# A change to a kernel

A Trainium2 kernel in Tile. Each change is traced through the code before it is run; then its result is given, and at the end why.

## The inputs

From the reference program:

~~~python
kernel_name = 'mk_gnn_preln_d1_gnn_r8_e1dc40'
_drawn_inputs = setup_inputs
def setup_inputs(seed: int=0):
    np.random.seed(seed)
    _w = jnp.asarray
    def _rec_inputs():
        import jax
        import jax.numpy as jnp
        _gk = jax.random.key(seed)
        x = -0.000202 + 1 * jax.random.normal(jax.random.fold_in(_gk, 1), (12500, 128), jnp.float32)
        src = jax.random.randint(jax.random.fold_in(_gk, 2), (200000,), 0, 12500, jnp.int32)
        dst = jax.random.randint(jax.random.fold_in(_gk, 3), (200000,), 0, 12500, jnp.int32)
        _o = jnp.argsort(dst, stable=True)
        src = src[_o]
        dst = dst[_o]
        edge_attr_128 = -8.16379e-05 + 0.999858 * jax.random.normal(jax.random.fold_in(_gk, 12), (200000, 128), jnp.float32)
        edge_weight = jax.random.uniform(jax.random.fold_in(_gk, 13), (200000,), jnp.float32, 0.0, 0.999998)
        return (x, src, dst, edge_attr_128, edge_weight)
    x, src, dst, edge_attr_128, edge_weight = _rec_inputs()
    def _L0_gnn_setup():
        import jax, jax.numpy as jnp
        import numpy as np
        N_NODES = 6250
        N_EDGES = 100000
        D = 128
        EPS = 1e-12
        key = jax.random.key(seed)
        ks = jax.random.split(key, 12)
        s = 1.0 / np.sqrt(D)
        return {'node_features': jax.random.normal(ks[0], (N_NODES, D), jnp.float32), 'edge_features': jax.random.normal(ks[1], (N_EDGES, D), jnp.float32), 'src': jax.random.randint(ks[2], (N_EDGES,), 0, N_NODES, jnp.int32), 'dst': jax.random.randint(ks[3], (N_EDGES,), 0, N_NODES, jnp.int32), 'edge_weight_raw': jax.random.uniform(ks[4], (N_EDGES,), jnp.float32), 'W_pool': jax.random.normal(ks[5], (D, D), jnp.float32) * s, 'b_pool': jnp.zeros((D,), jnp.float32), 'W1_self': jax.random.normal(ks[6], (D, D), jnp.float32) * s, 'W1_neigh': jax.random.normal(ks[7], (D, D), jnp.float32) * s, 'b1': jnp.zeros((D,), jnp.float32), 'W2_self': jax.random.normal(ks[8], (D, D), jnp.float32) * s, 'W2_neigh': jax.random.normal(ks[9], (D, D), jnp.float32) * s, 'b2': jnp.zeros((D,), jnp.float32)}
    _L0_gnn_all = _L0_gnn_setup()
    _L0_gnn_in = {k: v for k, v in _L0_gnn_all.items() if k in ('W_pool', 'b_pool', 'W1_self', 'W1_neigh', 'b1', 'W2_self', 'W2_neigh', 'b2')}
    del _L0_gnn_all
    return {'x': x, 'src': src, 'dst': dst, 'edge_attr_128': edge_attr_128, 'edge_weight': edge_weight, 'L0_gnn_W_pool': _L0_gnn_in['W_pool'], 'L0_gnn_b_pool': _L0_gnn_in['b_pool'], 'L0_gnn_W1_self': _L0_gnn_in['W1_self'], 'L0_gnn_W1_neigh': _L0_gnn_in['W1_neigh'], 'L0_gnn_b1': _L0_gnn_in['b1'], 'L0_gnn_W2_self': _L0_gnn_in['W2_self'], 'L0_gnn_W2_neigh': _L0_gnn_in['W2_neigh'], 'L0_gnn_b2': _L0_gnn_in['b2']}
def setup_inputs(seed=0):
    import zlib
    import numpy as np
    out = dict(_drawn_inputs(seed))
    spreads = {'L0_gnn_b_pool': (0.0, 0.8), 'L0_gnn_b1': (0.0, 0.8), 'L0_gnn_b2': (0.0, 0.1)}
    factors = {'edge_weight': 8.0, 'L0_gnn_W_pool': 8.0, 'L0_gnn_W1_neigh': 8.0, 'L0_gnn_W2_neigh': 8.0}
    for name, (base, spread) in spreads.items():
        noise = np.random.default_rng([zlib.crc32(name.encode()), seed]).standard_normal(out[name].shape)
        drawn = base * np.exp(spread * noise) if base else spread * noise
        out[name] = jnp.asarray(drawn.astype(out[name].dtype))
    for name, factor in factors.items():
        out[name] = (out[name] * factor).astype(out[name].dtype)
    return out
~~~

## The kernel

This version passes the check below. Parts that the changes do not touch are left out, as marked.

~~~python
from contextlib import ExitStack
import concourse.bass as bass
import concourse.tile as tile
from concourse import mybir
from concourse._compat import with_exitstack
F32 = mybir.dt.float32
BF16 = mybir.dt.bfloat16
I16 = mybir.dt.int16
I32 = mybir.dt.int32
U8 = mybir.dt.uint8
AF = mybir.ActivationFunctionType
OP = mybir.AluOpType
AX = mybir.AxisListType
PSUM = bass.MemoryType.PSUM
DRAM = bass.MemoryType.DRAM
P = 128
D = 128
G = 512
Q = 4
LW = 48
LAG = 4
NEG = -3.0e38
LN_EPS = 1e-5
TINY = 1e-12
PAST = 1 << 20
SLOW_B = 64
BL = 8
XC = 8
FIRST = 17
RING = 8
LATE = 4
EARLY = 3
WIDE = 18
LESS = 3 * WIDE
MID = 14
LEAST = LESS + 4 * MID
TABLES_AT = (8320, 58688)
BURST = 16
HIGH = 1.0e30
KEPT = 4
PAIR = 2
PART = 24
PART_AT = (0, 1, 9, 17)
ADDED = PART_AT[-1] + PART
SCRATCH = 8192
MORE = 3
REST = 256
LONG_REST = 320
@with_exitstack
def gnn_kernel(ctx, tc, x, src, dst, ew, w_pool, b_pool, w1s, w1n, b1, w2s, w2n, b2, out):
    nc = tc.nc
    N = x.shape[0]
    E = src.shape[0]
    HI = -(-N // P)
    NP = HI * P
    NF = N // P
    GF, TAIL = divmod(E, G)
    NG = GF + 1
    NT = -(-NG // P)
    RHO = N * G / E
    assert GF > LESS and NT == 4 and TAIL > 0 and TAIL % Q == 0 and E % SLOW_B == 0 and D == x.shape[1]
    const = ctx.enter_context(tc.tile_pool(name="const", bufs=1))
    dram = ctx.enter_context(tc.tile_pool(name="dram", bufs=1, space=DRAM))
    feat_d = dram.tile([NP, D], F32, name="feat_d")
    h_d = dram.tile([NP, D], F32, name="h_d")
    keep_d = dram.tile([NT * P, G], BF16, name="keep_d")
    s_d = dram.tile([2, NP], F32, name="s_d")
    at_d = dram.tile([2 * NT * P, G], I32, name="at_d")
    one_way, other_way = (const.tile([P, NP + LW], F32, name=f"way_{i}") for i in range(2))
# ... lines 70 to 72 left out
    srcT = const.tile([P, NT, Q, P], I32)
    ewT = const.tile([P, NT, Q, P], F32)
    w2T = const.tile([P, NT, Q, P], F32)
    locT = const.tile([P, NT, Q, P], BF16)
    lastT = const.tile([P, NT, Q // 2, P], F32)
    invT = const.tile([P, NT, Q // 2, P], F32)
    bases = const.tile([1, NT * P], I32)
    unfit = const.tile([1, 1], I32)
    W = {name: const.tile([P, D], F32, name=f"w_{name}") for name in ("pool", "1s", "1n", "2s", "2n")}
    b1_all, b2_all = (const.tile([P, D], F32, name=f"b_{i}") for i in range(2))
    spare = const.tile([P, LONG_REST], F32)
    bp_all = spare[:, :D]
    near_ones = const.tile([P, 3 * P], F32)
    ident = near_ones[:, P:2 * P]
    cols = const.tile([P, 2, LW], F32)
    both = ExitStack()
    rp = both.enter_context(tc.tile_pool(name="rows", bufs=1))
    gp = both.enter_context(tc.tile_pool(name="eg", bufs=1))
    prep = ExitStack()
    wk = prep.enter_context(tc.tile_pool(name="n0", bufs=2))
    ps = prep.enter_context(tc.tile_pool(name="n0p", bufs=2, space=PSUM))
    prep.enter_context(tc.manual_schedule())
    def node_groups():
        for t0 in range(0, HI, Q):
            yield t0, min(Q, HI - t0)
    def rows_of(a, t0, n):
        whole = min(n, NF - t0)
        if whole > 0:
            yield slice(0, whole), P, a[t0 * P:(t0 + whole) * P, :].rearrange("(q p) d -> p q d", p=P)
        if whole < n:
            yield slice(n - 1, n), N - NF * P, a[NF * P:N, :][:, None, :]
    full = [gp.tile([P, Q, D], F32, name=f"gt{k}") for k in range(RING + MORE)]
# ... lines 105 to 112 left out
    def buffer(g, wide):
        if not wide:
            return full[g % len(full)]
        if WIDE <= g < WIDE + 3:
            k = g - WIDE
            return (work(f"f{k}").rearrange("p (q d) -> p q d", d=D) if k < 2 else ewT[:, 1])
        h = g if g < WIDE else g - 3
        if h < LESS:
            return ring[h % WIDE]
        return mid[(h - LESS) % MID] if h < LEAST else full[(h - LEAST) % len(full)]
    dr = rp.tile([P, NT, G + 2], I32)
    er = rp.tile([P, NT, G], F32)
# ... lines 125 to 146 left out
    def runs(a, t0, n, q):
        return a[t0 * P:(t0 + n) * P, :].rearrange("(b p q) d -> p b (q d)", p=P, q=q)
    def in_runs(a, q):
        return a.rearrange("p (b q) d -> p b (q d)", q=q)
    def strided(a, t, n):
        t0 = t - t % n
        return a[:, t0 * P:(t0 + n) * P].rearrange("d (p q) -> d q p", q=n)[:, t % n, :]
    def load_x(t0, n):
        n = min(n, HI - t0)
        k = min(n, NF // Q * Q - t0)
        if k > 0:
            nc.sync.dma_start(in_runs(xs[:, t0:t0 + k, :], Q), runs(x, t0, k, Q))
            t0, n = t0 + k, n - k
        if n:
            for q, p, view in rows_of(x, t0, n):
                nc.sync.dma_start(xs[:p, t0 + q.start:t0 + q.stop, :], view)
# ... lines 163 to 171 left out
    bp_col = rp.tile([P, 1], F32)
    nc.sync.dma_start(bp_col, b_pool[:, None])
    b1_col, b2_col = (rp.tile([P, 1], F32, name=f"b{i}_col") for i in (1, 2))
    ones_w = rp.tile([P, P], F32)
    listed = rp.tile([P, P], I32)
# ... lines 177 to 193 left out
    diff = wk.tile([P, 3 * P], F32, bufs=1)
    nc.gpsimd.iota(diff, pattern=[[1, 3 * P]], base=-P, channel_multiplier=-1,
                   allow_small_or_imprecise_dtypes=True)
# ... lines 197 to 200 left out
    need = rp.tile([P, NT], F32)
    nc.gpsimd.iota(need, pattern=[[P, NT]], base=-LAG, channel_multiplier=1,
                   allow_small_or_imprecise_dtypes=True)
# ... lines 204 to 208 left out
    late_nodes = rp.tile([P, LATE], F32)
    nc.gpsimd.iota(late_nodes, pattern=[[P, LATE]], base=(HI - LATE) * P, channel_multiplier=1,
                   allow_small_or_imprecise_dtypes=True)
    sums = rp.tile([P, NT + 2], F32)
    counts = rp.tile([P, NT + 2], F32)
    heads = rp.tile([P, NT + 2], F32)
    bad = rp.tile([P, NT, 8], F32)
    for tl in (sums, counts, heads):
        nc.vector.memset(tl, 0.0)
    ones_r = rp.tile([P, G], BF16)
    nc.vector.memset(ones_r, 1.0)
    def work(name, n=G, dtype=F32):
        return rp.tile([P, n], dtype, name=f"r_{name}")
    def columns(get, f, n):
        pt = get()
        for j in range(n):
            nc.tensor.transpose(pt[:, j, :], f[:, j * P:(j + 1) * P], ident)
        return pt[:, :n, :]
    def carried(get, a, t, near, wrap, step):
        pe = get()[:, 0, 0:1]
        nc.tensor.matmul(pe, shift[near], a[:, t + 1:t + 2], start=True, stop=False)
        nc.tensor.matmul(pe, shift[wrap], a[:, t + 1 + step:t + 2 + step], start=False, stop=True)
        return pe
    def backwards(a):
        return bass.AP(tensor=a.tensor, offset=a.offset + G - 1, ap=[list(a.ap[0]), [-1, G]])
    def pairs(a):
        return a.rearrange("p (c two) -> p c two", two=2)
    def beside(get, f):
        pt = get().rearrange("p q n -> p (q n)")
        nc.scalar.activation(pt, f, AF.Copy)
        return pt
    def at_pairs(out, f, op):
        nc.vector.tensor_reduce(out, pairs(f), axis=AX.X, op=op)
    def edges1(get, t):
        before, cur, behind = (dr[:, t, i:i + G] for i in range(3))
# ... lines 244 to 276 left out
        first = work("first", 1)
# ... lines 278 to 281 left out
        nc.vector.tensor_tensor_scan(pw, goes, pw, first, op0=OP.mult, op1=OP.add)
# ... lines 283 to 302 left out
        before, cur, behind = (dr[:, t, i:i + G] for i in range(3))
# ... lines 304 to 327 left out
        first = work("first", 1)
# ... lines 329 to 332 left out
        nc.vector.tensor_tensor_scan(pc, goes, pc, first, op0=OP.mult, op1=OP.add)
# ... lines 334 to 337 left out
        pr = get().rearrange("p q n -> p (q n)")
# ... lines 339 to 357 left out
        first = work("first", 1)
# ... lines 359 to 370 left out
        before, cur, behind = (dr[:, t, i:i + G] for i in range(3))
# ... lines 372 to 386 left out
        for j, at in enumerate(PART_AT):
# ... lines 388 to 392 left out
        for j, at in enumerate(PART_AT):
# ... lines 394 to 407 left out
        after = work("after", 1)
# ... lines 409 to 416 left out
    def verdict(get):
        all_bad = work("first", 1)
        nc.vector.tensor_reduce(all_bad, bad, axis=AX.XY, op=OP.max)
        pu = get()[0:1, 0, 0:1]
        nc.tensor.matmul(pu, all_bad, ones_f, start=True, stop=True)
        yield
        nc.vector.tensor_copy(unfit, pu)
    ones_f = rp.tile([P, 1], F32)
    nc.vector.memset(ones_f, 1.0)
    eps = rp.tile([P, 1], F32)
    nc.vector.memset(eps, LN_EPS)
    def pq():
        return ps.tile([P, Q, P], F32, name="pq")
    def sources():
        for t in range(NT):
            f = wk.tile([P, G], F32, name="sf")
# ... lines 433 to 436 left out
            for layer in range(2):
                row = (layer * NT + t) * P
                place = wk.tile([P, G], I32, name="sa")
# ... lines 440 to 442 left out
            yield
    def edges_of(g):
        ne = G if g < GF else TAIL
        return *divmod(g, P), ne, [(j, min(P, ne - j * P)) for j in range(-(-ne // P))]
    def gather(gt, table_d, g, only=None, last=None, besides=()):
        t, r, ne, chunks = edges_of(g)
        limit = {} if last is None else dict(bounds_check=last, oob_is_err=False)
        for j, k in chunks if only is None else chunks[only:only + 1]:
            if any(c.j == j and c.takes(g) for c in besides):
                continue
            nc.gpsimd.indirect_dma_start(
                out=gt[:k, j, :], out_offset=None, in_=table_d[:, :],
                in_offset=bass.IndirectOffsetOnAxis(ap=srcT[:k, t, j, r:r + 1], axis=0), **limit)
            if table_d is not x:
                nc.gpsimd.memset(spare[:, :REST], 0.0)
            elif g > 0:
                nc.gpsimd.memset(spare, 0.0)
        return gt
    gts = {}
    raws = {}
    def raw_stats(r):
        mv = rp.tile([P, Q, 2], F32, name="raw_mv", bufs=3)
        for q in range(Q):
            st = rp.tile([P, 6], F32, name="raw_st", bufs=2)
            nc.vector.bn_stats(st, gts[r][:, q, :])
            nc.vector.bn_aggr(mv[:, q, :], st)
        rstd = rp.tile([P, Q], F32, name="raw_rstd", bufs=3)
        nc.scalar.activation(rstd, mv[:, :, 1], AF.Sqrt, bias=eps)
        raws[r] = mv, rstd
    def raw_scale(r):
        mv, rstd = raws[r]
        nc.vector.reciprocal(rstd, rstd)
        off = rp.tile([P, Q], F32, name="raw_off", bufs=3)
        nc.vector.scalar_tensor_tensor(off, mv[:, :, 0], -1.0, rstd, op0=OP.mult, op1=OP.mult)
        raws[r] = off, rstd
    def raw_norm(r):
        off, rstd = raws.pop(r)
        for q in range(Q):
            nc.scalar.activation(gts[r][:, q, :], gts[r][:, q, :], AF.Relu, bias=off[:, q:q + 1],
                                 scale=rstd[:, q:q + 1])
    def raw_columns(get, r):
        pt = raws[r] = get()
        for q in range(Q):
            nc.tensor.transpose(pt[:, q, :], gts[r][:, q, :], ident)
    def raw_back(r):
        nc.scalar.activation(gts[r], raws.pop(r), AF.Copy)
    def raw_product(get, r):
        pf = raws[r] = get()
        nc.tensor.matmul(pf.rearrange("p q n -> p (q n)"), W["pool"],
                         gts[r].rearrange("p q n -> p (q n)"), start=True, stop=True)
    ends = rp.tile([P, 4], F32)
    signs, zero_high = ends[:, 0:1], ends[:, 2:4]
    def sign_tiles(part):
        for k, v in enumerate((-1.0, 1.0)):
            nc.vector.memset(pairs(part)[:, :, k], v)
        for k, v in enumerate((0.0, HIGH)):
            nc.vector.memset(zero_high[:, k:k + 1], v)
        nc.vector.tensor_tensor(part, ident, part, OP.mult)
        nc.vector.tensor_reduce(signs, part, axis=AX.X, op=OP.add)
# ... lines 502 to 507 left out
    def split_bias():
        hi, mid = (wk.tile([P, D], BF16, name=f"b_{k}", bufs=1) for k in ("hi", "mid"))
        low, acc = (wk.tile([P, D], F32, name=f"b_{k}", bufs=1) for k in ("low", "acc"))
# ... lines 511 to 515 left out
        for k, part in ((1, mid), (2, low)):
            nc.vector.scalar_tensor_tensor(acc, part, ident[:, k:k + 1], acc, op0=OP.mult, op1=OP.add)
        rows = wk.tile([P, Q, D], BF16, name="b_rows", bufs=1)
# ... lines 519 to 521 left out
    def weight_rows(g, w):
        n = edges_of(g)[2]
        ws[g] = w
        nc.sync.dma_start(w[:, :n], ew[None, g * G:g * G + n].to_broadcast([P, n]))
    def keep_rows(g, kt):
        n = min(kt.shape[1], NG - g)
        rows = keep_d[g:g + n, :]
        nc.sync.dma_start(kt[:, :n, :], bass.AP(tensor=rows.tensor, offset=rows.offset,
                                                ap=[[0, P], [G, n], [1, G]]))
        for k in range(n):
            kts[g + k] = kt[:, k, :]
    def clip(g, on_scalar):
        t0, n = groups[g]
        pf = pfs.pop(g)
        fr = wk.tile([P, Q, D], F32, name="fr", bufs=3)
        if on_scalar:
            nc.scalar.activation(fr[:, :n, :], pf[:, :n, :], AF.Relu)
        else:
            nc.vector.tensor_scalar(fr[:, :n, :], pf[:, :n, :], 0.0, None, op0=OP.max)
        nc.sync.dma_start(runs(feat_d, t0, n, n), in_runs(fr[:, :n, :], n))
    for i in range(len(groups) + 3):
        at = [groups[i - k] if 0 <= i - k < len(groups) else None for k in range(3)]
        if at[1]:
# ... lines 545 to 547 left out
            off = wk.tile([P, Q], F32, name="off")
            nc.vector.tensor_tensor(off, offs.pop(i - 1), rstd, OP.mult)
            xn = wk.tile([P, Q, D], F32, name="xn")
            pt = pts[i - 1] = ps.tile([P, Q, P], F32, name="pt")
# ... lines 552 to 559 left out
        if at[0]:
            t0, n = at[0]
            mv = wk.tile([P, Q, 2], F32, name="mv")
            if n < Q:
                nc.vector.memset(mv, 1.0)
            for q in range(n):
                st = wk.tile([P, 6], F32, name="st")
                nc.vector.bn_stats(st, xs[:, t0 + q, :])
                nc.vector.bn_aggr(mv[:, q, :], st)
            rstd = rstds[i] = wk.tile([P, Q], F32, name="rstd")
            nc.scalar.activation(rstd, mv[:, :, 1], AF.Sqrt, bias=eps)
            offs[i] = ps.tile([P, Q], F32, name="neg")
            nc.vector.tensor_scalar(offs[i], mv[:, :, 0], -1.0, None, op0=OP.mult)
        if at[2]:
# ... lines 574 to 576 left out
            pf = pfs[i - 2] = ps.tile([P, Q, D], F32, name="pf")
# ... lines 578 to 588 left out
        if i == 3:
            sign_tiles(wk.tile([P, P], F32, name="signed", bufs=1))
# ... lines 591 to 600 left out
        if i == len(groups) - 1:
            w_first, kt_first = (rp.tile([P, G], F32, name=f"r_f{k}") for k in range(2))
# ... lines 603 to 619 left out
        for _ in steps:
            pass
    prep.close()
    def background():
        for t in range(1, NT):
            yield P * t - 2 * KEPT, edges1, t
        for t in range(NT):
            yield NG, edges2, t
        for t in reversed(range(NT)):
            yield NG, edges3, t
        for t in range(NT):
            yield NG, fitness, t
        yield NG, lambda get, t: verdict(get), 0
    class Columns:
        def __init__(self, engine, copy, ahead_of, table, layer, lists, slot, after, lead, j, every, first, end,
                     even=False, within=8):
            self.engine, self.copy, self.ahead_of = engine, copy, ahead_of
# ... lines 637 to 653 left out
        def takes(self, g):
            return g in self.place
        def column(self, at):
            at = at.with_bounds(min_val=self.at, max_val=self.at + 4 * (N - 1), guaranteed_mod_val=0, out_of_modulus=4)
            return self.table[:, bass.ds(at - self.at, 4)].bitcast(F32)
        def load(self, g, _):
            row = self.layer * NT * P + g
            nc.sync.dma_start(self.lists[self.place[g]], at_d[row:row + 1, self.j * P:(self.j + 1) * P])
            self.ready.add(g)
        def places_of(self, g, r):
            _, self.held[g, r] = nc.values_load_multi_w_load_instructions(
                self.lists[self.place[g]][:, r:r + BURST], [self.engine], min_val=self.at,
                max_val=self.at + 4 * (N - 1),
                skip_runtime_bounds_check_because="sources of edges are nodes, as the gathers have it")
        def fetch(self, g, r):
            if (g, r) not in self.held:
                self.places_of(g, r)
            self.copy(self.slot(g), r, [self.column(at) for at in self.held.pop((g, r))])
            now = next(k for k, o in enumerate(self.order) if o[:2] == (g, r))
            for g2, r2, turn in self.order[now + 1:now + 2]:
                if g2 in self.ready:
                    self.pending = g2, r2
                    if self.ahead_of is not None and (not self.ahead_of or turn == self.order[now][2]):
                        self.ahead()
        def ahead(self):
            if self.pending:
                self.places_of(*self.pending)
                self.pending = None
        def fetch_one(self, i):
            left = self.plan.get(i, [])
            for n, (step, g, r) in enumerate(left):
                if step == self.fetch:
                    del left[n]
                    step(g, r)
                    break
        def turn(self, i, *steps):
            for step, g, r in self.plan.get(i, ()):
                if step in steps:
                    step(g, r)
    def lists_of(k):
        return [listed[at:at + 1, :] for at in (64 * k, 64 * k + 32)]
    def by_scalar(out, in_, **scale):
        nc.scalar.activation(out, in_, AF.Copy, **scale)
    def one_by_one(slot, r, columns_read):
        for e, column in enumerate(columns_read, r):
            by_scalar(slot[:, e:e + 1], column)
    def two_by_two(slot, r, columns_read):
        for e in range(0, BURST, 2):
            nc.vector.scalar_tensor_tensor(slot[:, r + e:r + e + 2], zero_high, columns_read[e],
                                           columns_read[e + 1].to_broadcast([P, 2]),
                                           op0=OP.subtract, op1=OP.min)
    def pairs_of(g):
        t, r, ne, _ = edges_of(g)
        return t, r, ne, [(j, min(P, ne // 2 - j * P)) for j in range(-(-ne // (2 * P)))]
    def wide1(t):
        return Q if t < (HI - LATE) // Q * Q else PAIR if t < HI - LATE else 1
    def wide2(t):
        return Q if t < NF // Q * Q else 1
    def turns(wide, behind, least=0):
        out = {}
        g = i = 0
        for n in range(HI):
            while g < NG - 1 and (g + 1 - LAG) * RHO < (n - n % wide(n) + wide(n)) * P:
                g += 1
            i = max(i + 1, g + behind, least)
            out[i] = n
        return out
    held = {}
    def first_of(g):
        return max(0, int((g - LAG) * RHO) - 1)
    def window_at(engine, g):
        if g % BL == 0 or engine not in held:
            lo = g // BL * BL
            _, held[engine] = nc.values_load_multi_w_load_instructions(
                bases[0:1, lo:min(lo + BL, NG)], [engine], min_val=0, max_val=N - 1,
                skip_runtime_bounds_check_because="destinations of edges are nodes, as the gathers have it")
        return held[engine][g % BL]
    own = {}
    def linear(ps, t, n, nT, self_w, neigh_w, bias=None):
        po = own.pop(t, None)
        if po is None:
            po = ps.tile([P, D], F32, name="pn")
            linear_own(po, t, self_w, n)
        if bias is not None:
            nc.tensor.matmul(po, ident, bias, start=False, stop=False)
        nc.tensor.matmul(po, nT, W[neigh_w], start=False, stop=True)
        return po
    def linear_own(po, t, self_w, n=1):
        nc.tensor.matmul(po, strided(turned_to[self_w], t, n), W[self_w], start=True, stop=False)
    together = {}
    def nodes1(wk, ps, t, nT, store=True):
# ... lines 745 to 747 left out
        r = wk.tile([P, D], F32, name="r", bufs=2)
        nc.vector.tensor_tensor(r, po, b1_all, OP.add)
        yield
        sq = wk.tile([P, D], F32, name="sq", bufs=1)
        ss = wk.tile([P, 1], F32)
# ... lines 753 to 755 left out
        nc.vector.tensor_scalar(ss, ss, TINY, None, op0=OP.max)
# ... lines 757 to 759 left out
        else:
            if t % n == 0:
                together["h"] = wk.tile([P, n, D], F32, name=f"h{n}", bufs=2)
            both_h = together["h"]
            h = both_h[:, t % n, :]
        nc.vector.tensor_scalar(h, r, 0.0, ss, op0=OP.max, op1=OP.mult)
# ... lines 766 to 770 left out
        ph = ps.tile([P, P], F32, name="pn")
# ... lines 772 to 774 left out
    def flat(a):
        return a.rearrange("p q n -> p (q n)")
    def linear_quad(pn, t, agg, self_w, neigh_w):
        c = slice(t * P, (t + Q) * P)
        po = flat(pn())
        nc.tensor.matmul(po, W[self_w], turned_to[self_w][:, c], start=True, stop=False)
        nc.tensor.matmul(po, W[neigh_w], agg[:, c], start=False, stop=True)
        return po
    def quad1(wk, pn, t):
        po = linear_quad(pn, t, agg1, "1s", "1n")
        yield
        sq = wk.tile([P, G], F32, name="sq4", bufs=1)
        hT = wk.tile([P, G], F32, name="hT4", bufs=1)
# ... lines 788 to 790 left out
        ss = flat(pn())
        nc.tensor.matmul(ss, ones_w, sq, start=True, stop=True)
        yield
        nc.scalar.activation(sq, ss, AF.Sqrt)
        yield
        c = slice(t * P, (t + Q) * P)
        nc.vector.tensor_scalar(sq, sq, TINY, None, op0=OP.max)
        nc.vector.reciprocal(sq, sq)
# ... lines 799 to 804 left out
        h = wk.tile([P, G], F32, name="sq4", bufs=1).rearrange("p (q d) -> p q d", d=D)
        nc.scalar.activation(h, ph, AF.Copy)
        nc.sync.dma_start(runs(h_d, t, Q, Q), in_runs(h, Q))
    def quad2(wk, pn, t, xr):
        po = linear_quad(pn, t, agg2, "2s", "2n")
        yield
        oT = wk.tile([P, G], F32, name="oT4", bufs=1)
# ... lines 812 to 817 left out
        o = wk.tile([P, Q, D], F32, name="o4", bufs=2)
        nc.vector.tensor_tensor(o, pt, xr, OP.add)
        nc.sync.dma_start(runs(out, t, Q, Q), in_runs(o, Q))
    def x_rows(wk, t, n, bufs):
        xr = wk.tile([P, n, D], F32, name=f"xr{n}", bufs=bufs)
        if n > 1:
            nc.sync.dma_start(in_runs(xr, n), runs(x, t, n, n))
        else:
            (q, p, view), = rows_of(x, t, 1)
            nc.sync.dma_start(xr[:p], view)
        return xr
    def nodes2(wk, ps, t, n, nT, xr):
# ... lines 830 to 832 left out
        if t % n == 0:
            together["o"] = wk.tile([P, n, D], F32, name=f"o{n}", bufs=2)
# ... lines 835 to 841 left out
    def stages(steps):
        for _ in steps:
            pass
    with tc.manual_schedule(), tc.tile_pool(name="ew", bufs=3) as wk, \
            tc.tile_pool(name="ep", bufs=3, space=PSUM) as ps:
        jobs = [(due, job(lambda: ps.tile([P, Q, P], F32, name="pq", bufs=1), t)) for due, job, t in background()]
        def side_step():
            while jobs:
                due, steps = jobs[0]
                if next(steps, jobs) is jobs:
                    jobs.pop(0)
                elif i < due:
                    break
        pms, scs, sels, prs, rws, pas = ({} for _ in range(6))
        bycol = []
        for k, engine, copy, j, every, first in ((0, mybir.EngineType.DVE, two_by_two, 1, 6.5, FIRST + 14), (1, mybir.EngineType.Activation, one_by_one, 3, 8, FIRST + 16),):
            def slot(g, j=j):
                return buffer(g, True)[:, j, :]
            def multiplied(g, _, j=j, slot=slot):
                nc.tensor.matmul(pms[g][:, j * P:(j + 1) * P], W["pool"], slot(g), start=True, stop=True)
            def cut(g, _, k=k, j=j):
                part = pms[g][:, j * P:(j + 1) * P]
                for sign, some in ((1.0, part),) if k else ((-1.0, pairs(part)[:, :, 0]), (1.0, pairs(part)[:, :, 1])):
                    nc.scalar.activation(some, some, AF.Relu, bias=bp_col, scale=sign)
            bycol.append(Columns(engine, copy, k == 0, one_way, 0, lists_of(k), slot,
                                 ((0, multiplied), (0, cut)), 1, j, every, first, NG - 1))
            bycol[-1].multiplied, bycol[-1].cut = multiplied, cut
        two_pr = ps.tile([P, 2, Q // 2, D], F32, bufs=1)
        turn = turns(wide1, 6)
        busy = {}
        def keep_tile():
            return wk.tile([P, KEPT, G], BF16, name="kt", bufs=2)
        def begin_node():
            if i in turn:
                n = turn[i]
                if wide1(n) < Q:
                    st = nodes1(wk, ps, n, strided(agg1, n, wide1(n)))
                    next(st)
                    busy[i + 1, 1] = st
                elif n % Q == 0:
                    st = quad1(wk, pn, n)
                    next(st)
                    for k, at in ((1, 1), (2, 2), (3, 1), (4, 3), (5, 6), (6, 7)):
                        busy[i + k, -at] = st
        def due(k):
            return i - k if 0 <= i - k < NG else None
        def window_copy(g):
            if g is not None:
                at = window_at(mybir.EngineType.Activation, g).with_bounds(
                    min_val=first_of(g), max_val=N - 1, guaranteed_mod_val=0, out_of_modulus=1)
                nc.scalar.activation(agg1[:, bass.ds(at, LW)], pas.pop(g), AF.Copy)
        def node_stage(k):
            if (i, k) in busy:
                st = busy.pop((i, k))
                next(st, None)
                if 0 < k < 5:
                    busy[i + 1, k + 1] = st
            if k > 0:
                node_stage(-k)
        def pq():
            return ps.tile([P, Q, P], F32, name="pq", bufs=1)
        def pn():
            return ps.tile([P, Q, P], F32, name="pn")
        keep_rows(2, keep_tile())
        carry = NEG
        for i in range(max(turn) + 6):
            if i == NG - 8:
                h_late = work("f0")
                early = [er[:, e].rearrange("p (q d) -> p q d", d=D) for e in range(EARLY)]
                nc.vector.memset(er[:, :EARLY], 0.0)
            if i >= NG:
                window_copy(due(5))
            node_stage(5)
            node_stage(-7)
            if i % KEPT == 0 and i and i + 2 < NG:
                keep_rows(i + 2, keep_tile())
            if FIRST <= i < NG:
                gts[i] = gather(buffer(i, True), feat_d, i, besides=bycol)
            if i + 1 < NG:
                weight_rows(i + 1, wk.tile([P, G], F32, name="gs", bufs=2))
            if i < NG:
                pms[i] = ps.tile([P, G], F32, name="pm", bufs=3)
            if i < FIRST:
                if i > 0:
                    nc.scalar.activation(pms[i], raws.pop(i).rearrange("p q n -> p (q n)"), AF.Relu, bias=bp_col)
                if i + 1 < FIRST:
                    raw_columns(pn, i + 1)
                if i + 2 < FIRST:
                    raw_scale(i + 2)
                    raw_norm(i + 2)
                if i + 1 < FIRST:
                    raw_back(i + 1)
            elif i < NG:
                gt = gts.pop(i)
                for c in bycol:
                    c.turn(i, c.multiplied, c.cut)
                for j, k in reversed(edges_of(i)[3]):
                    if any(c.j == j and c.takes(i) for c in bycol):
                        continue
                    nc.tensor.transpose(pms[i][:, j * P:j * P + k], gt[:k, j, :], ident[:k, :k])
            if NG - 2 <= i < NG:
                window_copy(due(5))
            g = due(3)
            if g is not None:
                t, r, ne, chunks = pairs_of(g)
                rws[g] = wk.tile([P, Q // 2, D], F32, name="rows", bufs=2)
                pr = prs.pop(g)
                for j, k in (((slice(0, Q // 2), P),) if ne == G else chunks):
                    nc.scalar.activation(rws[g][:k, j, :], pr[:k, j, :], AF.Copy)
            g = due(1)
            if g is not None:
                ne = edges_of(g)[2]
                kt, pm = kts.pop(g), pms.pop(g)
                nc.vector.tensor_tensor_scan(pm[:, :ne], kt[:, :ne], pm[:, :ne], carry,
                                             op0=OP.add, op1=OP.max)
            picks = []
            if due(3) is not None:
                t, r, _, chunks = pairs_of(due(3))
                sel = sels[due(3)] = wk.tile([P, Q // 2, LW], F32, name="sel", bufs=2)
                picks = [(sel[:k, j, :], k, t, j, r) for j, k in chunks]
            def pick():
                if picks:
                    part, k, t, j, r = picks.pop(0)
                    nc.vector.tensor_scalar(part, cols[:k, 1, :], lastT[:k, t, j, r:r + 1],
                                            invT[:k, t, j, r:r + 1], op0=OP.is_equal, op1=OP.mult)
            for c in bycol[:1]:
                c.ahead()
            pick()
            if g is not None:
                carry = pm[:, ne - 1:ne]
                sc = scs[g] = wk.tile([P, G // 2], F32, name="sc", bufs=2)
                two = pm[:, :ne].rearrange("p (c two) -> p c two", two=2)
                new = kt[:, :ne].bitcast(I16).rearrange("p (c two) -> p c two", two=2)
                nc.vector.tensor_copy(sc[:, :ne // 2], two[:, :, 1])
            pick()
            if g is not None:
                nc.vector.copy_predicated(sc[:, :ne // 2], new[:, :, 1], two[:, :, 0])
            if i < NG:
                n = edges_of(i)[2]
                rows = pms[i] if i else gts[i].rearrange("p q n -> p (q n)")
                nc.vector.tensor_tensor(pms[i][:, :n], rows[:, :n], ws.pop(i)[:, :n], OP.mult)
                gts.pop(i, None)
            node_stage(1)
            node_stage(3)
            node_stage(4)
            node_stage(-6)
            if i < NG - 2:
                begin_node()
            g = due(2)
            if g is not None:
                prs[g] = two_pr[:, g % 2]
                sc = scs.pop(g)
                for j, k in pairs_of(g)[3]:
                    nc.tensor.transpose(prs[g][:k, j, :], sc[:, j * P:j * P + k], ident)
            if i < NG - 2:
                window_copy(due(5))
            g = due(4)
            if g is not None:
                chunks = pairs_of(g)[3]
                pas[g] = ps.tile([P, D], F32, name="pn")[:, :LW]
                rows, sel = rws.pop(g), sels.pop(g)
                for j, k in chunks:
                    nc.tensor.matmul(pas[g], rows[:k, j, :], sel[:k, j, :], start=j == 0,
                                     stop=j == len(chunks) - 1)
            if i >= NG - 2:
                begin_node()
            n = HI - 2 + i - NG
            if n in (HI - 2, HI - 1) and turn.get(i + 5) == n:
                own[n] = ps.tile([P, G], F32, name="pm", bufs=3)[:, :D]
                linear_own(own[n], n, "1s")
            node_stage(2)
            if i + 1 < FIRST:
                raw_product(pq, i + 1)
            if i + 3 < FIRST:
                raw_stats(i + 3)
            if i >= FIRST and i % 3:
                side_step()
            for c in bycol:
                c.turn(i, c.load, c.fetch)
        assert not busy
        i = NG
        side_step()
        for e in range(EARLY):
            gather(early[e], h_d[:(HI - LATE) * P], e, last=(HI - LATE) * P - 1)
    with tc.manual_schedule(), tc.tile_pool(name="ew2", bufs=3) as wk, \
            tc.tile_pool(name="ep2", bufs=2, space=PSUM) as ps:
        place = ps.tile([P, 2, Q, PART], F32, bufs=1)
        hit, iota = place[:, 0], place[:, 1]
        flip = ps.tile([P, 2, P], F32, bufs=1)
        for j, at in enumerate(PART_AT):
            nc.vector.tensor_copy(iota[:, j, :], cols[:, 0, at:at + PART])
        bycol = []
        for k, engine, copy, j, every, first in ((0, mybir.EngineType.DVE, two_by_two, 1, 3, 13), (1, mybir.EngineType.Activation, one_by_one, 2, 8, 15),):
            def slot(g, j=j):
                return buffer(g, False)[:, j, :]
            def turned(g, _, k=k, slot=slot):
                nc.tensor.transpose(flip[:, k], slot(g), ident)
            def back(g, _, k=k, slot=slot):
                by_scalar(slot(g), flip[:, k], **({} if k else {"scale": signs}))
            bycol.append(Columns(engine, copy, False if k else None, other_way, 1, lists_of(k), slot,
                                 ((-2, turned), (0, back)), 4, j, every, first, NG - 5, True, 5))
            bycol[-1].turned, bycol[-1].back = turned, back
        nc.vector.memset(agg2, 0.0)
        ss, pas, xrs = ({} for _ in range(3))
        def places(g):
            t, r, _, _ = edges_of(g)
            nc.vector.tensor_tensor(hit, iota, locT[:, t, :, r:r + 1].to_broadcast([P, Q, PART]), OP.is_equal)
        def weighted(g):
            t, r, _, _ = edges_of(g)
            ss[g] = wk.tile([P, Q, PART], F32, name="s")
            nc.vector.tensor_tensor(ss[g], hit, w2T[:, t, :, r:r + 1].to_broadcast([P, Q, PART]), OP.mult)
        def window_product(g):
            chunks = edges_of(g)[3]
            pas[g] = ps.tile([P, ADDED], F32, name="pa", bufs=3)
            gt, s = gts.pop(g), ss.pop(g)
            for j, k in reversed(chunks):
                nc.tensor.matmul(pas[g][:, PART_AT[j]:PART_AT[j] + PART], gt[:k, j, :], s[:k, j, :],
                                 start=j == len(chunks) - 1, stop=j == 0, skip_group_check=True)
        def window_add(g, at):
            n = ADDED if g < GF else PART_AT[len(edges_of(g)[3]) - 1] + PART
            nc.vector.tensor_tensor(agg2[:, bass.ds(at, n)], pas.pop(g)[:, :n], agg2[:, bass.ds(at, n)], OP.add)
        sbs = []
        for e in range(EARLY):
            sbs.append(wk.tile([P, G], I32, name=f"sb{e}", bufs=1))
            nc.sync.dma_start(sbs[e], src[None, e * G:(e + 1) * G].to_broadcast([P, G]))
        def early_groups():
            for e in range(EARLY):
                one = dr.bitcast(F32)[:, :LATE, :G]
                for k in range(LATE):
                    nc.vector.tensor_scalar(one[:, k, :], sbs[e], late_nodes[:, k:k + 1], None, op0=OP.is_equal)
                    if k % 2:
                        yield
                pl = ps.tile([P, Q, D], F32, name="pl", bufs=1)
# ... lines 1075 to 1077 left out
                                         start=k == 0, stop=k == LATE - 1)
                    yield
                nc.vector.tensor_tensor(early[e], pl, early[e], OP.add)
                places(e)
                weighted(e)
                yield
                gts[e] = early[e]
                window_product(e)
                yield
                _, at = nc.values_load_multi_w_load_instructions(
                    bases[0:1, e:e + 1], [mybir.EngineType.DVE], min_val=0, max_val=N - 1,
                    skip_runtime_bounds_check_because="destinations of edges are nodes, as the gathers have it")
                window_add(e, at[0])
                yield
        turn = turns(wide2, 3, 2 * EARLY * (Q + 6))
        late, quads = None, {}
        def pn():
            return ps.tile([P, Q, P], F32, name="pn")
        def quad_stage(k):
            if (i, k) in quads:
                next(quads.pop((i, k)), None)
        first_groups = early_groups()
        for i in range(max(turn) + 2):
            for c in bycol:
                c.turn(i, c.load)
            if EARLY <= i < NG:
                gts[i] = gather(buffer(i, False), h_d, i, besides=bycol)
                places(i)
            for c in bycol[:1]:
                c.ahead()
                c.fetch_one(i)
            if EARLY <= i < NG:
                weighted(i)
            if i + 4 in turn:
                n = turn[i + 4]
                if n % wide2(n) == 0:
                    xr = x_rows(wk, n, wide2(n), 2)
                xrs[n] = xr
            if late is not None:
                stages(late)
                late = None
            quad_stage(1)
            quad_stage(3)
            for c in bycol[:1]:
                c.ahead()
                c.fetch_one(i)
            if i in turn:
                n, xr = turn[i], xrs.pop(turn[i])
                if wide2(n) < Q:
                    late = nodes2(wk, ps, n, 1, strided(agg2, n, 1), xr)
# ... lines 1128 to 1133 left out
            g = i - 1
            if EARLY <= g < NG:
                window_product(g)
            quad_stage(2)
            if i >= EARLY and i % 2:
                next(first_groups, None)
            if i == NG - 1:
                for n in (HI - 2, HI - 1):
                    own[n] = flip[:, 0] if n % 2 else ps.tile([P, Q, D], F32, name="pl", bufs=1)[:, 0]
                    linear_own(own[n], n, "2s")
            g = i - 2
            if EARLY <= g < NG:
                window_add(g, window_at(mybir.EngineType.DVE, g))
            for c in bycol[:1]:
                c.ahead()
            for c in bycol:
                c.turn(i, c.back)
            for c in bycol:
                c.turn(i, c.turned)
            for c in bycol[1:]:
                c.fetch_one(i)
            for c in bycol:
                c.turn(i, c.fetch)
        assert late is None and not quads
    both.close()
    def each_edge(wk, body):
        with tc.For_i(0, E, SLOW_B) as e0:
            si = wk.tile([1, SLOW_B], I32)
            di = wk.tile([1, SLOW_B], I32)
            wb = wk.tile([P, SLOW_B], F32)
            nc.sync.dma_start(si, src[None, bass.ds(e0, SLOW_B)])
            nc.sync.dma_start(di, dst[None, bass.ds(e0, SLOW_B)])
            nc.sync.dma_start(wb, ew[None, bass.ds(e0, SLOW_B)].to_broadcast([P, SLOW_B]))
            for i in range(SLOW_B):
                s = nc.vector.value_load(si[0:1, i:i + 1], min_val=0, max_val=N - 1)
                d = nc.vector.value_load(di[0:1, i:i + 1], min_val=0, max_val=N - 1)
                body(bass.ds(s, 1), bass.ds(d, 1), wb[:, i:i + 1])
    flag = nc.values_load(unfit[0:1, 0:1], min_val=0, max_val=P)
    with tc.If(flag > 0):
        with tc.tile_pool(name="gt", bufs=1) as tp, tc.tile_pool(name="gw", bufs=2) as wk, \
                tc.tile_pool(name="gp", bufs=2, space=PSUM) as ps:
# ... lines 1175 to 1177 left out
            def count(s, d, w):
                nc.vector.tensor_tensor(acc[:, d], acc[:, d], w, OP.add)
                nc.vector.tensor_scalar(flat[:, d], flat[:, d], 1.0, None, op0=OP.add)
            each_edge(wk, count)
            for t0, n in node_groups():
                c = slice(t0 * P, (t0 + n) * P)
                k = n * P
                s1 = wk.tile([P, Q * P], F32)
                nc.vector.tensor_scalar(s1[:, :k], acc[:, c], TINY, None, op0=OP.max)
                nc.vector.reciprocal(s1[:, :k], s1[:, :k])
                s2 = wk.tile([P, Q * P], F32)
# ... lines 1189 to 1195 left out
            tab = tp.tile([P, NP], F32)
            bp_col = tp.tile([P, 1], F32)
            nc.sync.dma_start(bp_col, b_pool[:, None])
            for t in range(HI):
                (q, p, view), = rows_of(x, t, 1)
                xr = wk.tile([P, D], F32, name="gx")
                nc.vector.memset(xr, 0.0)
                nc.sync.dma_start(xr[:p, :], view[:, 0, :])
                st = wk.tile([P, 6], F32)
                mv = wk.tile([P, 2], F32)
# ... lines 1206 to 1211 left out
                pt = ps.tile([P, P], F32)
                nc.tensor.transpose(pt, xr, ident)
                nc.scalar.activation(h0T[:, t, :], pt, AF.Relu)
            for t0, n in node_groups():
                pf = ps.tile([P, Q * P], F32)
# ... lines 1217 to 1220 left out
            def scaled(i, t, acc):
                sb = wk.tile([P, P], F32)
                nc.sync.dma_start(sb, s_d[i:i + 1, t * P:(t + 1) * P].to_broadcast([P, P]))
                nT = wk.tile([P, P], F32)
                nc.vector.tensor_tensor(nT, acc[:, t * P:(t + 1) * P], sb, OP.mult)
                return nT
            def largest(s, d, w):
                nc.vector.scalar_tensor_tensor(acc[:, d], tab[:, s], w, acc[:, d],
                                               op0=OP.mult, op1=OP.max)
# ... lines 1230 to 1234 left out
            def add(s, d, w):
                nc.vector.scalar_tensor_tensor(sums2[:, d], table2[:, s], w, sums2[:, d],
                                               op0=OP.mult, op1=OP.add)
# ... lines 1238 to 1240 left out
_INS = ["x", "src", "dst", "edge_weight", "L0_gnn_W_pool", "L0_gnn_b_pool", "L0_gnn_W1_self",
        "L0_gnn_W1_neigh", "L0_gnn_b1", "L0_gnn_W2_self", "L0_gnn_W2_neigh", "L0_gnn_b2"]
def build(inputs):
# ... lines 1244 to 1248 left out
    for name in _INS:
        a = np.ascontiguousarray(inputs[name])
        arrays[f"in_{name}"] = a
        args.append(nc.dram_tensor(f"in_{name}", a.shape, mybir.dt.from_np(a.dtype),
                                   kind="ExternalInput").ap())
    args.append(nc.dram_tensor("out", inputs["x"].shape, F32, kind="ExternalOutput").ap())
# ... lines 1255 to 1257 left out
def kernel(**inputs):
    from concourse.bass_utils import run_bass_kernel_spmd
    nc, arrays = build(inputs)
    return run_bass_kernel_spmd(nc, [arrays], core_ids=[0]).results[0]["out"]
~~~

## The check

Each version is built for the chip and then run in the instruction-level simulator with its race detector on. The run must end, and the outputs must be finite and agree with the reference within bounds. A version can fail by a data race, a semaphore race, a deadlock, NaN or inf, wrong values, a read of memory that it has not written, or a refusal by the build. The simulator fills memory that was never written with NaN and refuses most reads of bytes that still belong to an earlier tile. Tile gives a tile its slot at its first write; tiles of one tag take their slots in the order in which the code first writes them, while other ready work may be reordered; a deadlock over slots is found when the kernel is built.

## Change 1, to the kernel above

~~~diff
--- before.py
+++ after.py
@@ -854,7 +854,7 @@
                     break
         pms, scs, sels, prs, rws, pas = ({} for _ in range(6))
         bycol = []
-        for k, engine, copy, j, every, first in ((0, mybir.EngineType.DVE, two_by_two, 1, 6.5, FIRST + 14), (1, mybir.EngineType.Activation, one_by_one, 3, 8, FIRST + 16),):
+        for k, engine, copy, j, every, first in ((0, mybir.EngineType.DVE, two_by_two, 1, 5.25, FIRST + 13), (1, mybir.EngineType.Activation, one_by_one, 3, 5.25, FIRST + 13),):
             def slot(g, j=j):
                 return buffer(g, True)[:, j, :]
             def multiplied(g, _, j=j, slot=slot):
@@ -946,8 +946,8 @@
                 t, r, ne, chunks = pairs_of(g)
                 rws[g] = wk.tile([P, Q // 2, D], F32, name="rows", bufs=2)
                 pr = prs.pop(g)
-                for j, k in (((slice(0, Q // 2), P),) if ne == G else chunks):
-                    nc.scalar.activation(rws[g][:k, j, :], pr[:k, j, :], AF.Copy)
+                for j, k in chunks:
+                    nc.scalar.activation(rws[g][:k, j, :], pr[:k, j, :], AF.Copy, scale=invT[:k, t, j, r:r + 1])
             g = due(1)
             if g is not None:
                 ne = edges_of(g)[2]
@@ -956,16 +956,17 @@
                                              op0=OP.add, op1=OP.max)
             picks = []
             if due(3) is not None:
-                t, r, _, chunks = pairs_of(due(3))
+                t, r, edges, chunks = pairs_of(due(3))
                 sel = sels[due(3)] = wk.tile([P, Q // 2, LW], F32, name="sel", bufs=2)
-                picks = [(sel[:k, j, :], k, t, j, r) for j, k in chunks]
+                whole = ((slice(0, Q // 2), P),)
+                picks = [(sel[:k, j, :], lastT[:k, t, j, r:r + 1]) for j, k in (whole if edges == G else chunks)]
             def pick():
                 if picks:
-                    part, k, t, j, r = picks.pop(0)
-                    nc.vector.tensor_scalar(part, cols[:k, 1, :], lastT[:k, t, j, r:r + 1],
-                                            invT[:k, t, j, r:r + 1], op0=OP.is_equal, op1=OP.mult)
-            for c in bycol[:1]:
-                c.ahead()
+                    part, at = picks.pop(0)
+                    number = cols[:part.shape[0], 1, :]
+                    if len(part.shape) > 2:
+                        number = cols[:, 1:2, :].to_broadcast(list(part.shape))
+                    nc.vector.tensor_tensor(part, number, at.to_broadcast(list(part.shape)), OP.is_equal)
             pick()
             if g is not None:
                 carry = pm[:, ne - 1:ne]
@@ -1025,13 +1026,13 @@
             gather(early[e], h_d[:(HI - LATE) * P], e, last=(HI - LATE) * P - 1)
     with tc.manual_schedule(), tc.tile_pool(name="ew2", bufs=3) as wk, \
             tc.tile_pool(name="ep2", bufs=2, space=PSUM) as ps:
-        place = ps.tile([P, 2, Q, PART], F32, bufs=1)
-        hit, iota = place[:, 0], place[:, 1]
+        hit = ps.tile([P, PAIR, Q, PART], F32, bufs=1)
+        iota = wk.tile([P, 1, Q, PART], F32, bufs=1)
         flip = ps.tile([P, 2, P], F32, bufs=1)
         for j, at in enumerate(PART_AT):
-            nc.vector.tensor_copy(iota[:, j, :], cols[:, 0, at:at + PART])
+            nc.vector.tensor_copy(iota[:, 0, j, :], cols[:, 0, at:at + PART])
         bycol = []
-        for k, engine, copy, j, every, first in ((0, mybir.EngineType.DVE, two_by_two, 1, 3, 13), (1, mybir.EngineType.Activation, one_by_one, 2, 8, 15),):
+        for k, engine, copy, j, every, first in ((0, mybir.EngineType.DVE, two_by_two, 1, 3.5, 13), (1, mybir.EngineType.Activation, one_by_one, 2, 4.75, 14),):
             def slot(g, j=j):
                 return buffer(g, False)[:, j, :]
             def turned(g, _, k=k, slot=slot):
@@ -1043,13 +1044,17 @@
             bycol[-1].turned, bycol[-1].back = turned, back
         nc.vector.memset(agg2, 0.0)
         ss, pas, xrs = ({} for _ in range(3))
-        def places(g):
+        def weights(g, n=PAIR):
             t, r, _, _ = edges_of(g)
-            nc.vector.tensor_tensor(hit, iota, locT[:, t, :, r:r + 1].to_broadcast([P, Q, PART]), OP.is_equal)
-        def weighted(g):
-            t, r, _, _ = edges_of(g)
-            ss[g] = wk.tile([P, Q, PART], F32, name="s")
-            nc.vector.tensor_tensor(ss[g], hit, w2T[:, t, :, r:r + 1].to_broadcast([P, Q, PART]), OP.mult)
+            n = min(n, P - r, NG - g)
+            part = [P, n, Q, PART]
+            def of(a):
+                return a[:, t, :, r:r + n].rearrange("p q n -> p n q")[:, :, :, None].to_broadcast(part)
+            both = wk.tile([P, PAIR, Q, PART], F32, name="s")
+            nc.vector.tensor_tensor(hit[:, :n], iota.to_broadcast(part), of(locT), OP.is_equal)
+            nc.vector.tensor_tensor(both[:, :n], hit[:, :n], of(w2T), OP.mult)
+            for k in range(n):
+                ss[g + k] = both[:, k]
         def window_product(g):
             chunks = edges_of(g)[3]
             pas[g] = ps.tile([P, ADDED], F32, name="pa", bufs=3)
@@ -1078,8 +1083,7 @@
                                          start=k == 0, stop=k == LATE - 1)
                     yield
                 nc.vector.tensor_tensor(early[e], pl, early[e], OP.add)
-                places(e)
-                weighted(e)
+                weights(e, 1)
                 yield
                 gts[e] = early[e]
                 window_product(e)
@@ -1102,12 +1106,11 @@
                 c.turn(i, c.load)
             if EARLY <= i < NG:
                 gts[i] = gather(buffer(i, False), h_d, i, besides=bycol)
-                places(i)
+                if i not in ss:
+                    weights(i)
             for c in bycol[:1]:
                 c.ahead()
                 c.fetch_one(i)
-            if EARLY <= i < NG:
-                weighted(i)
             if i + 4 in turn:
                 n = turn[i + 4]
                 if n % wide2(n) == 0:
~~~

### Trace

1. The hunks, in order.
- H1: first-loop `Columns` arguments become `every` 5.25 and `first` 30 for both engines. This touches `plan`, `place`, `lists_of(k)` and the `buffer(g, True)` slots.
- H2: the `rws` copy goes per chunk and gains `scale=invT[:k, t, j, r:r + 1]`. It reads PSUM `two_pr` and writes tag `rows`.
- H3: `sel` becomes a plain `is_equal` through `tensor_tensor` on `cols` and `lastT`, one instruction per whole group. One `c.ahead()` call is removed.
- H4: PSUM `place` is replaced by PSUM `hit` [128, 2, 4, 24]. `iota` moves to SBUF as [128, 1, 4, 24]. Second-loop `every`/`first` become 3.5/13 and 4.75/14.
- H5: `weights(g, n)` replaces `places` and `weighted`. Tag `s` doubles to [128, 2, 4, 24].
- H6: `early_groups` calls `weights(e, 1)`.
- H7: the main loop calls `weights(i)` when `i not in ss`.

2. Constants. E = 200000 gives GF = 390, TAIL = 320, NG = 391, NT = 4. `pairs_of` gives chunks (0,128),(1,128) for a whole group and (0,128),(1,32) for group 390.

3. H2 and H3, value. The matmul `pas[g], rows[:k, j, :], sel[:k, j, :]` sums over partition p the product rows[p,d]·sel[p,w]. Before, sel[p,w] was (cols == last[p])·inv[p]. Now rows[p,d] carries inv[p], with the same `[:k, t, j, r]` index, so the product is unchanged. In H2, `t, r` come from `pairs_of(g)` with `g = due(3)`, the group that `sel` also uses. A `[k,1]` fp32 SBUF scale on a Copy has the form of `scale=signs` in `back`, and the Trainium skill, "ScalarE: Activation LUTs", allows a per-partition pointer as scale. `invT` was read for group `due(3)` at trip i before and still is, now from ScalarE, and Tile tracks that read. Could `inv` be inf on an unselected row? The old form would have computed 0·inf there and produced NaN too, so an inf in `inv` would be no new fault.

4. H3, shapes. For a whole group `part` is [128,2,48], `number` is `cols[:, 1:2, :]` broadcast to [128,2,48], and `lastT[:128, t, 0:2, r:r+1]` of shape [128,2,1] broadcasts likewise. For group 390 the parts are [128,48] and [32,48], with `at` [k,1]. Both inputs are in SBUF from partition 0, so the two-quadrant hang condition is not met. The second `pick()` finds an empty list on whole groups. `edges` is a fresh name and leaves `ne` of `due(1)` intact for `carry = pm[:, ne - 1:ne]`. All bytes the matmul reads are written.

5. The removed `c.ahead()`. It only ran `places_of(*self.pending)`, a register load with no wait that another instruction depends on. `fetch` covers a miss: `if (g, r) not in self.held: self.places_of(g, r)`. A stale `pending` is overwritten by a later `fetch`, or fired by `self.ahead()` right after being set afresh. With `ahead_of` True, same-turn look-ahead still happens. This closes.

6. H4 and H5, space and operands. `hit` holds 2·4·24·4 = 768 bytes, as `place` did: one bank. `iota` adds 384 bytes per partition at bufs=1, and `s` grows from 3×384 to 3×768, in all 1536 bytes more. The SBUF total cannot be formed from the printed lines. `is_equal` writes fp32 to PSUM from two SBUF inputs (fp32 and bf16, both from partition 0). The multiply has one PSUM input, within the one-PSUM-input limit in the Trainium skill, "PSUM — Partial Sum Buffer". Each operand has three free dims. `iota` is filled for j = 0..3 before the first `weights`. Only VectorE touches `hit`.

7. H7, trips. Trip 3: `weights(3)` sets ss[3], ss[4]. Trip 4 finds 4 in ss, since `window_product(g = i - 1)` pops ss[4] only in trip 5. Pairs run (3,4)…(125,126). Trip 127: r = 127, n = min(2,1) = 1. Trip 128: t = 1, r = 0, pairs (128,129)…(254,255), and onward even-aligned. Trip 390: t = 3, r = 6, n = min(2,122,1) = 1. The rearranged `a[:, t, :, r:r+n]` puts group g+k at `both[:, k]`. Each (t, r) read was read before, so no unwritten column is touched.

8. Slots of tag `s`, bufs 3. Does the longer life of a pair tile, with early tiles between, close a cycle? A pair written at odd trip i is last read by TensorE in trip i+2. `next(first_groups)` runs on odd trips only, so an early tile written late in trip m is read by `window_product(e)` late in trip m+2. The write order is P(m), E(m), P(m+2), P(m+4). E(m) takes the slot of P(m−4), read in trip m−2. P(m+2) takes the slot of P(m−2), read in trip m. P(m+4) takes the slot of E(m), read in trip m+2. P(m+6) takes that of P(m+2), read in trip m+4. Every release precedes the write in program order, and at most three tiles are live: P(m), E(m), P(m+2). Around 127 the tiles S(127), P(128) are live together at trip 128 at the most, and P(125) ended in trip 127. No cycle forms.

9. `ss` clash with early groups: keys 0..2 belong to `weights(e, 1)`, and the main loop starts at 3. `hit[:, :1]` is rewritten and read within one call on VectorE, ordered by Tile.

10. H1 and the second half of H4. The lines that build `place`, `plan` and `order` in `Columns.__init__` are left out. The printed lines show: `gather` and the transposes skip a chunk by the same `c.j == j and c.takes(g)` test, so coverage agrees for any set of groups. The two engines use different j (1 and 3, then 1 and 2), so an equal `first` writes disjoint chunks of one buffer, and `cut` works on disjoint columns of `pms[g]`. Fractional `every` was already passed (6.5). Each engine has two list rows, and Tile orders a reload after the reads of that row. Tighter spacing makes fetches start nearer to the previous group's; with `within` 8 and 5 against spacings 5.25 and 4.75, and rings of 11 to 18 buffers, whether the plan stays in order cannot be traced from the printed code.

11. Weighing. Steps 3 to 9 find no fault: values, shapes, slots and operands all close. Two items stay unformed rather than faulty: the denser `Columns` plan and 1536 extra SBUF bytes. The riskiest new access that can be traced is TensorE's read of `both[:, 1]` two trips after its write, closed by `ss[g + k] = both[:, k]` with `if i not in ss` and three slots. The forecast is a pass.

Verdict before the run: it passes the check (chance of passing: 66 in 100).

### Result

The version passed the check.

## Why change 1 passed

A near version read memory that it had not written, or went out of bounds:

~~~text
RuntimeError: Attempt to read data for psum tensor pm_68524 (id: 1045) accessed memory that's potentially conflicting with
  - pm_68370 (line 923, id: 1037)
~~~

From that version to this one:

~~~diff
--- before.py
+++ after.py
@@ -957,8 +957,8 @@
             picks = []
             if due(3) is not None:
-                t, r, ne, chunks = pairs_of(due(3))
+                t, r, edges, chunks = pairs_of(due(3))
                 sel = sels[due(3)] = wk.tile([P, Q // 2, LW], F32, name="sel", bufs=2)
                 whole = ((slice(0, Q // 2), P),)
-                picks = [(sel[:k, j, :], lastT[:k, t, j, r:r + 1]) for j, k in (whole if ne == G else chunks)]
+                picks = [(sel[:k, j, :], lastT[:k, t, j, r:r + 1]) for j, k in (whole if edges == G else chunks)]
             def pick():
                 if picks:
~~~

The easiest place to break is the unpacking `t, r, edges, chunks = pairs_of(due(3))`. It stands between `ne = edges_of(g)[2]` for `g = due(1)` and the later uses `carry = pm[:, ne - 1:ne]` and `two = pm[:, :ne]`. The rule comes from the code and the check: a read of `pm` must stay inside the columns that its own group wrote. The fresh name `edges` leaves `ne` as the edge count of `due(1)`; the kernel before the change kept it with `_`.

The near version unpacked into `ne`. The two counts differ with both groups present only in trip 391: `due(1)` is group 390 with TAIL = 320 edges, and `due(3)` is group 388 with 512. Group 390 writes `pm` in chunks of 128, 128 and 64, columns 0 to 319. With `ne` = 512, `two` spans columns 0 to 511, so columns 320 to 511 are read while they still belong to an earlier tile of tag `pm`, which is the message: `pm_68524` conflicting with `pm_68370`. The reader is likely `tensor_copy(sc[:, :ne // 2], two[:, :, 1])`; the message does not name it. The transposes of group 390 take only columns 0 to 159 of `sc`, so the stale values would likely go unused on a chip (not run).

The trace in hindsight. The forecast was right. Step 4 decided it by noting that `edges` leaves `ne` intact, though step 11 ranked tag `s` as the riskiest place. Step 8 miscounts its rotation of three slots: "P(m+4) takes the slot of E(m)" and "P(m+6) takes that of P(m+2)". Continuing its own order, P(m+4) follows P(m) and P(m+6) follows E(m), both last read in trip m+2, so no cycle forms either way. Step 10 rested on the left-out `Columns.__init__` lines, and step 6 could not form the SBUF total. The pass settles both for the build and the simulator: the changed plan gives right values and the 1536 extra bytes fit. Step 11 calls that plan denser, which holds for three of its four spacings; the second loop's VectorE spacing widens, from 3 to 3.5.

To carry over. When an edit in a pipelined loop body unpacks a size for one lagged group, check that the name does not replace the size that later lines use for another lag, and run the trip where only one of the two groups is the short tail.
